# Expert dispatch rewritten from a row scatter into slots to a gather by an inverted slot-to-token table, with the semaphores, DRAM buffer and queues that serve it

A Trainium2 kernel in raw Bass, reviewed for correctness before it was run.

## The reference

~~~python
import numpy as np
import jax
import jax.numpy as jnp
def _softmax(x, axis=-1):
    return jax.nn.softmax(x, axis=axis)
def _gelu(x):
    return jax.nn.gelu(x, approximate=True)
def _silu(x):
    return jax.nn.silu(x)
def _sigmoid(x):
    return jax.nn.sigmoid(x)
def _layernorm(x, axis=-1, eps=1e-05):
    m = jnp.mean(x, axis=axis, keepdims=True)
    v = jnp.var(x, axis=axis, keepdims=True)
    return (x - m) / jnp.sqrt(v + eps)
def _scatter_add(tgt, idx, src, axis=0):
    return tgt.at[idx].add(src)
def _segment_sum(src, seg, n):
    return jax.ops.segment_sum(src, seg, n)
kernel_name = 'mk_gps_d1_gnn_r8_7d5517'
def setup_inputs(seed: int=0):
    np.random.seed(seed)
    _w = jnp.asarray
    def _rec_inputs():
        import jax
        import jax.numpy as jnp
        _gk = jax.random.key(seed)
        x = -8.776e-05 + 1 * jax.random.normal(jax.random.fold_in(_gk, 1), (1250, 512), jnp.float32)
        src = jax.random.randint(jax.random.fold_in(_gk, 2), (20000,), 0, 1250, jnp.int32)
        dst = jax.random.randint(jax.random.fold_in(_gk, 3), (20000,), 0, 1250, jnp.int32)
        _o = jnp.argsort(dst, stable=True)
        src = src[_o]
        dst = dst[_o]
        return (x, src, dst)
    x, src, dst = _rec_inputs()
    def _L0_gnn_setup():
        import jax, jax.numpy as jnp
        import numpy as np
        N_NODES = 1250
        N_EDGES = 20000
        D = 512
        key = jax.random.key(seed)
        k_h, k_e, k_w1, k_w2 = jax.random.split(key, 4)
        h = jax.random.normal(k_h, (N_NODES, D), dtype=jnp.float32)
        edge_index = jax.random.randint(k_e, (2, N_EDGES), 0, N_NODES, dtype=jnp.int64)
        scale = 1.0 / np.sqrt(D)
        W1 = jax.random.normal(k_w1, (D, D), dtype=jnp.float32) * scale
        b1 = jnp.zeros((D,), dtype=jnp.float32)
        W2 = jax.random.normal(k_w2, (D, D), dtype=jnp.float32) * scale
        b2 = jnp.zeros((D,), dtype=jnp.float32)
        return {'h': h, 'edge_index': edge_index, 'W1': W1, 'b1': b1, 'W2': W2, 'b2': b2}
    _L0_gnn_all = _L0_gnn_setup()
    _L0_gnn_in = {k: v for k, v in _L0_gnn_all.items() if k in ('W1', 'b1', 'W2', 'b2')}
    del _L0_gnn_all
    def _L0_mix_setup():
        import jax, jax.numpy as jnp
        import numpy as np
        NUM_HEADS = 8
        def _reference_tuple_inner(x, Wq, bq, Wk, bk, Wv, bv):
            R, C, E = x.shape
            H = NUM_HEADS
            D = E // H
            q = (x @ Wq.T + bq).reshape(R, C, H, D).transpose(0, 2, 1, 3)
            k = (x @ Wk.T + bk).reshape(R, C, H, D).transpose(0, 2, 1, 3)
            v = (x @ Wv.T + bv).reshape(R, C, H, D).transpose(0, 2, 1, 3)
            q = q.mean(axis=0)
            k = k.mean(axis=0)
            q = jax.nn.softmax(q, axis=-1) * D ** (-0.5)
            k = jax.nn.softmax(k, axis=-2)
            attn_weights = jnp.einsum('hnd,hmd->hnm', q, k)
            context = jnp.einsum('hnd,bhne->bhde', k, v)
            out = jnp.einsum('hnd,bhde->bhne', q, context)
            out = out.transpose(0, 2, 1, 3).reshape(R, C, E)
            return (out, attn_weights)
        key = jax.random.key(seed)
        ks = jax.random.split(key, 7)
        R, C, E = (64, 256, 512)
        x = jax.random.normal(ks[0], (R, C, E), dtype=jnp.float32)
        s = 0.02
        Wq = jax.random.normal(ks[1], (E, E), dtype=jnp.float32) * s
        bq = jax.random.normal(ks[2], (E,), dtype=jnp.float32) * s
        Wk = jax.random.normal(ks[3], (E, E), dtype=jnp.float32) * s
        bk = jax.random.normal(ks[4], (E,), dtype=jnp.float32) * s
        Wv = jax.random.normal(ks[5], (E, E), dtype=jnp.float32) * s
        bv = jax.random.normal(ks[6], (E,), dtype=jnp.float32) * s
        return {'x': x, 'Wq': Wq, 'bq': bq, 'Wk': Wk, 'bk': bk, 'Wv': Wv, 'bv': bv}
    _L0_mix_all = _L0_mix_setup()
    _L0_mix_in = {k: v for k, v in _L0_mix_all.items() if k in ('Wq', 'bq', 'Wk', 'bk', 'Wv', 'bv')}
    del _L0_mix_all
    def _L0_ffn_setup():
        import jax, jax.numpy as jnp
        import numpy as np
        B, S, D, H, E = (4, 1024, 512, 256, 8)
        key = jax.random.key(seed)
        ks = jax.random.split(key, 7)
        scale = 1.0 / np.sqrt(D)
        return {'x': jax.random.normal(ks[0], (B, S, D), dtype=jnp.float32), 'Wg': jax.random.normal(ks[1], (D, E), dtype=jnp.float32) * scale, 'bg': jnp.zeros((E,), dtype=jnp.float32), 'W1': jax.random.normal(ks[2], (E, D, H), dtype=jnp.float32) * scale, 'b1': jnp.zeros((E, H), dtype=jnp.float32), 'W2': jax.random.normal(ks[3], (E, H, D), dtype=jnp.float32) * (1.0 / np.sqrt(H)), 'b2': jnp.zeros((E, D), dtype=jnp.float32)}
    _L0_ffn_all = _L0_ffn_setup()
    _L0_ffn_in = {k: v for k, v in _L0_ffn_all.items() if k in ('Wg', 'bg', 'W1', 'b1', 'W2', 'b2')}
    del _L0_ffn_all
    return {'x': x, 'src': src, 'dst': dst, 'L0_gnn_W1': _L0_gnn_in['W1'], 'L0_gnn_b1': _L0_gnn_in['b1'], 'L0_gnn_W2': _L0_gnn_in['W2'], 'L0_gnn_b2': _L0_gnn_in['b2'], 'L0_mix_Wq': _L0_mix_in['Wq'], 'L0_mix_bq': _L0_mix_in['bq'], 'L0_mix_Wk': _L0_mix_in['Wk'], 'L0_mix_bk': _L0_mix_in['bk'], 'L0_mix_Wv': _L0_mix_in['Wv'], 'L0_mix_bv': _L0_mix_in['bv'], 'L0_ffn_Wg': _L0_ffn_in['Wg'], 'L0_ffn_bg': _L0_ffn_in['bg'], 'L0_ffn_W1': _L0_ffn_in['W1'], 'L0_ffn_b1': _L0_ffn_in['b1'], 'L0_ffn_W2': _L0_ffn_in['W2'], 'L0_ffn_b2': _L0_ffn_in['b2']}
def reference(x, src, dst, L0_gnn_W1, L0_gnn_b1, L0_gnn_W2, L0_gnn_b2, L0_mix_Wq, L0_mix_bq, L0_mix_Wk, L0_mix_bk, L0_mix_Wv, L0_mix_bv, L0_ffn_Wg, L0_ffn_bg, L0_ffn_W1, L0_ffn_b1, L0_ffn_W2, L0_ffn_b2):
    import jax
    import jax.numpy as jnp
    def _L0_gnn_ref(h, edge_index, W1, b1, W2, b2):
        import jax, jax.numpy as jnp
        import numpy as np
        N_NODES = 1250
        N_EDGES = 20000
        D = 512
        send, rec = (edge_index[0], edge_index[1])
        agg = jax.ops.segment_sum(h[send], rec, num_segments=h.shape[0])
        x = h + agg
        x = jax.nn.relu(x @ W1 + b1)
        x = x @ W2 + b2
        return x
    def _L0_mix_ref(x, Wq, bq, Wk, bk, Wv, bv):
        import jax, jax.numpy as jnp
        import numpy as np
        NUM_HEADS = 8
        def _reference_tuple_inner(x, Wq, bq, Wk, bk, Wv, bv):
            R, C, E = x.shape
            H = NUM_HEADS
            D = E // H
            q = (x @ Wq.T + bq).reshape(R, C, H, D).transpose(0, 2, 1, 3)
            k = (x @ Wk.T + bk).reshape(R, C, H, D).transpose(0, 2, 1, 3)
            v = (x @ Wv.T + bv).reshape(R, C, H, D).transpose(0, 2, 1, 3)
            q = q.mean(axis=0)
            k = k.mean(axis=0)
            q = jax.nn.softmax(q, axis=-1) * D ** (-0.5)
            k = jax.nn.softmax(k, axis=-2)
            attn_weights = jnp.einsum('hnd,hmd->hnm', q, k)
            context = jnp.einsum('hnd,bhne->bhde', k, v)
            out = jnp.einsum('hnd,bhde->bhne', q, context)
            out = out.transpose(0, 2, 1, 3).reshape(R, C, E)
            return (out, attn_weights)
        return _reference_tuple_inner(x, Wq, bq, Wk, bk, Wv, bv)[0]
    def _L0_ffn_ref(x, Wg, bg, W1, b1, W2, b2):
        import jax, jax.numpy as jnp
        import numpy as np
        B, S, D, H, E = (4, 1024, 512, 256, 8)
        b, s, d = x.shape
        xf = x.reshape(-1, d)
        logits = xf @ Wg + bg
        scores = jax.nn.softmax(logits, axis=-1)
        top_s, top_i = jax.lax.top_k(scores, 1)
        idx = top_i[:, 0]
        sc = top_s[:, 0]
        n_experts = Wg.shape[1]
        out = jnp.zeros_like(xf)
        for e in range(n_experts):
            h = jax.nn.relu(xf @ W1[e] + b1[e]) @ W2[e] + b2[e]
            out = jnp.where((idx == e)[:, None], h, out)
        out = out * sc[:, None]
        return out.reshape(b, s, d)
    edge_index = jnp.stack([src, dst])
    xn = _layernorm(x, axis=-1)
    x = x + _L0_gnn_ref(xn, edge_index, L0_gnn_W1, L0_gnn_b1, L0_gnn_W2, L0_gnn_b2) + _L0_mix_ref(xn[None], L0_mix_Wq, L0_mix_bq, L0_mix_Wk, L0_mix_bk, L0_mix_Wv, L0_mix_bv)[0]
    x = x + _L0_ffn_ref(_layernorm(x, axis=-1)[None], L0_ffn_Wg, L0_ffn_bg, L0_ffn_W1, L0_ffn_b1, L0_ffn_W2, L0_ffn_b2)[0]
    return x
_drawn_inputs = setup_inputs
def setup_inputs(seed=0):
    import zlib
    import numpy as np
    out = dict(_drawn_inputs(seed))
    spreads = {'L0_gnn_b1': (0.0, 0.306),
     'L0_gnn_b2': (0.0, 0.1),
     'L0_ffn_bg': (0.0, 0.36),
     'L0_ffn_b1': (0.0, 0.8),
     'L0_ffn_b2': (0.0, 0.624)}
    factors = {'L0_mix_Wq': 8.0,
     'L0_mix_bq': 64.0,
     'L0_mix_Wk': 8.0,
     'L0_mix_bk': 64.0,
     'L0_mix_Wv': 8.0,
     'L0_mix_bv': 50.636}
    for name, (base, spread) in spreads.items():
        noise = np.random.default_rng([zlib.crc32(name.encode()), seed]).standard_normal(out[name].shape)
        drawn = base * np.exp(spread * noise) if base else spread * noise
        out[name] = jnp.asarray(drawn.astype(out[name].dtype))
    for name, factor in factors.items():
        out[name] = (out[name] * factor).astype(out[name].dtype)
    return out
~~~

## The kernel before

This version passed the check below.

Parts that the change does not touch are left out, as marked.

~~~python
from contextlib import ExitStack
import numpy as np
import concourse.bass as bass
from concourse import mybir
ALU = mybir.AluOpType
ACT = mybir.ActivationFunctionType
AX = mybir.AxisListType
F32 = mybir.dt.float32
F16 = mybir.dt.float16
I32 = mybir.dt.int32
P = 128
N, D = 1250, 512
T = -(-N // P)
NPAD = T * P
LAST = N - (T - 1) * P
K4 = D // P
HEADS, DH = 8, 64
CH = ((0, 420), (420, 420), (840, 410))
NCH = len(CH)
EDGES = 20000
EC = -(-EDGES // P)
ECP = 256
ECF = 160
WN = 24
KEYS = WN * T
WINDOWS = 54
WCH = 5
PAIRS = WINDOWS * WCH
GATHERS = 3
PG = PAIRS // GATHERS
ATW = WINDOWS * WN
PAD_DST = ATW
WPAIRS = WINDOWS // 2
NE, HID = 8, 256
ET = (N + NE * (P - 1)) // P
SLOTS = ET * P
ROW = D + 4
NO_TOKEN = 1 << 20
WS = 64.0
HS = 0.125
KS = 4096.0
EPS = 1e-5
C_ID, C_THR = 0, P
C_K = C_THR + PAIRS
C_WK = C_K + GATHERS
C_C = C_WK + GATHERS
C_J = C_C + 2
C_TRI = C_J + NE
C_TILE = C_TRI + NE * NE
C_TOK = C_TILE + ET * NE
C_ALL = C_TOK + T
H_IOTA, H_TRI, H_ONE = 0, KEYS, KEYS + P
H_ALL = KEYS + 2 * P
R_BQ, R_BV, R_B2, R_BG = 0, D, 2 * D, 3 * D
R_ALL = 3 * D + NE
B_K, B_G1, B_F1 = 0, K4, 2 * K4
B_ALL = 2 * K4 + 2 * NE
# ... lines 58 to 76 left out
    h[:, H_ONE:H_ONE + P] = 1
    return f, h
def build(nc, x, edges, edge_cols, wk, wq, wv, g1, g2, w1, w2, wg, rows, b2f, cols, cf, ch, out):
    ctx = ExitStack()
    with ctx:
        def sb(name, shape, dt=F32):
            return ctx.enter_context(nc.sbuf_tensor(name, shape, dt))
        def sem(name):
            return ctx.enter_context(nc.semaphore(name))
        slot_rows = nc.dram_tensor("slot_rows", (SLOTS, ROW), F32, kind="Internal").ap()
        AT_W, E_W, KF_W, XT_W = ATW * T // 2, T * D, 2 * NPAD, K4 * NPAD
        one = sb("one", [P, AT_W + E_W + KF_W + XT_W])
        two = sb("two", [P, 2 * XT_W])
        def halves(region, start, words, pattern, **dims):
            w = words // 2
            return [region[:, start + i * w:start + (i + 1) * w].bitcast(F16).rearrange(pattern, **dims)
                    for i in range(2)]
        at = one[:, 0:AT_W].bitcast(F16).rearrange("p (a d) -> p a d", a=T)
        e_nat = halves(one, AT_W, E_W, "p (t n) -> p t n", t=T)
# ... lines 96 to 111 left out
        X = sb("X", [P, T, ROW])
# ... lines 113 to 122 left out
        QR = 4
        qs = [qf[:, s, :] for s in range(2)] + [kf[:, 0, s * D:(s + 1) * D] for s in range(2)]
        YR = 4
# ... lines 126 to 132 left out
        used = [0]
        def sm(n, dt=F32):
            a = small[:, used[0]:used[0] + n]
            used[0] += n
# ... lines 137 to 140 left out
        ps = ctx.enter_context(nc.psum_tensor("ps", [P, 8, 512], F32))
        TB, AB, PB = 0, 2, 4
# ... lines 143 to 146 left out
        GW = GATHERS * P
# ... lines 148 to 163 left out
        wgs = sm(K4 * NE).bitcast(F16).rearrange("p (k s e) -> p k s e", k=K4, s=2)
        lgle = sm(2 * T * NE)
        lg, le = (lgle[:, i * T * NE:(i + 1) * T * NE].rearrange("p (t e) -> p t e", t=T) for i in range(2))
        oh, rk = sm2(T, NE), sm2(T, NE)
        vio = [rk.rearrange("p a b -> p (a b)")[:, 0:WINDOWS]]
        vio += [one[:, AT_W + E_W + K4 * D + WINDOWS * i:AT_W + E_W + K4 * D + WINDOWS * (i + 1)] for i in range(4)]
        ohp = sm((2 * T - 1) * NE // 2).bitcast(F16)
        ohh = ohp[:, (T - 1) * NE:].rearrange("p (t e) -> p t e", t=T)
        valid, lmax, lsum, lpick = sm(T), sm(T), sm(T), sm(T)
        slot_i = sm(T, I32)
        ne_i, tiles, base, ends = sm(NE, I32), sm(NE), sm(NE), sm(NE)
        tri_p = rk.rearrange("p a b -> p (a b)")[:, 0:NE * NE].rearrange("p (a b) -> p a b", a=NE)
        tile_p = lgle[:, 0:ET * NE].rearrange("p (j e) -> p j e", j=ET)
        texp_f, texp = sm(ET), sm(ET, I32)
        fill = qf[:, :, :].rearrange("p s n -> p (s n)")[:, 0:ROW]
        def sems(names):
            return [sem(n) for n in names.split()]
        consts_in, etab_in, rows_in, cols_in, wg_in, b2f_in, pad_zero = sems("consts_in etab_in rows_in cols_in wg_in b2f_in pad_zero")
        x_in, w_in, row_in, out_done = sems("x_in0 x_in1"), sems("w_in0 w_in1"), sems("row_in0 row_in1"), sems("out_done0 out_done1 out_done2 out_done3")
        w_hi, w_lo, wg_hi, wg_lo = sems("w_hi w_lo wg_hi wg_lo")
        ln_step, ln_var, ln_sd, xnf_ok, xnh_ok, xnl_ok = sems("ln_step ln_var ln_sd xnf_ok xnh_ok xnl_ok")
        tr_done, tr_hi, tr_free = sems("tr_done tr_hi tr_free")
        ed_range, ed_before, ed_count, ed_idx, ed_int, ed_key, ed_turned, ed_vio, ed_viotot = sems(
            "ed_range ed_before ed_count ed_idx ed_int ed_key ed_turned ed_vio ed_viotot")
        ed_got = sems("ed_got0 ed_got1 ed_got2")
        vio_ok, flag_ok, oh_zero = sems("vio_ok flag_ok oh_zero")
        oh_ok, cnt_win, cnt_free, at_ok = sems("oh_ok cnt_win cnt_free at_ok")
        gen_in, gen_step, gen_oh, gen_mm, gen_ev = sems("gen_in gen_step gen_oh gen_mm gen_ev")
        pj_done, pj_hi, pj_free = sems("pj_done pj_hi pj_free")
        kf_zero, k_max, k_exp, k_rec, k_norm = sems("kf_zero k_max k_exp k_rec k_norm")
        q_max, q_exp, q_rec, q_norm = sems("q_max q_exp q_rec q_norm")
        xb_ok, ct_zero, ct_f, ct_hi, ct_lo, b1s_ok, r_lo, pads_ok = sems(
            "xb_ok ct_zero ct_f ct_hi ct_lo b1s_ok r_lo pads_ok")
        l2_step, l2_var, l2_sd, xf_ok, gate_done, g_step, g_exp, rank_done = sems(
            "l2_step l2_var l2_sd xf_ok gate_done g_step g_exp rank_done")
        fill_ok, fill_out, tok_ok, slot_ok, sent, texp_ok = sems("fill_ok fill_out tok_ok slot_ok sent texp_ok")
        f_x, f_tr, f_hi, f_xt, f_h, f_hr, f_hf, f_hl, f_y, f_yb, f_out = sems(
            "f_x f_tr f_hi f_xt f_h f_hr f_hf f_hl f_y f_yb f_out")
        J_K, J_Q = 0, NCH * K4
        J_G = J_Q + T
        J_C = J_G + K4
        J_A = J_C + 1
        J_1 = J_A + NCH * K4
        J_2 = J_1 + NCH * K4
        J_END = J_2 + T
        FREE0 = 3
        T_X, T_E = 0, T
        T_Q = T_E + NCH * K4
        T_F = T_Q + T
        ETB = ((0, 4), (4, 4), (8, 2))
        CK, CQ, CG = 0, NCH * K4, NCH * K4 + T
        assert CG + 5 == WPAIRS
        BLOCKS = [(m, c, n0, w) for m in range(K4) for c, (n0, w) in enumerate(CH)]
        WHALVES = 10
# ... lines 218 to 220 left out
        LN_GROUPS = (range(0, 5), range(5, T))
        INV_STEPS = 5
        block = ctx.enter_context(nc.Block())
        @block.sync
        def _(sp):
            sp.dma_start(X[:, 0:5, 0:D], x[0:5 * P, :].rearrange("(t p) n -> p t n", p=P)).then_inc(x_in[0], 16)
            sp.dma_start(X[:, 5:9, 0:D], x[5 * P:9 * P, :].rearrange("(t p) n -> p t n", p=P)).then_inc(x_in[1], 16)
            sp.wait_ge(pad_zero, 1)
            sp.dma_start(X[0:LAST, T - 1, 0:D], x[(T - 1) * P:N, :]).then_inc(x_in[1], 16)
            for i in range(WHALVES):
                if i >= 2:
                    sp.wait_ge(w_lo, i - 1)
                sp.dma_start(stage[:, i % 2, :].rearrange("p (k n) -> p k n", k=2),
                             w_dram[i // 2][:, 2 * (i % 2):2 * (i % 2) + 2, :]).then_inc(w_in[i % 2], 16)
            for first, last, at_ in ((4, 6, 0), (0, 4, 2), (6, 8, 6)):
                with sp.Fori(first, last) as e:
                    sp.wait_ge(w_lo, WHALVES - 1 + 2 * (e - first + at_))
                    sp.dma_start(stage[:, 0, :].rearrange("p (k n) -> p k n", k=K4),
                                 w1[bass.ds(e * D, D), :].rearrange("(k p) n -> p k n", p=P)).then_inc(w_in[0], 16)
                    sp.wait_ge(w_lo, WHALVES + 2 * (e - first + at_))
                    sp.dma_start(stage[:, 1, :].rearrange("p (k n) -> p k n", k=2),
                                 w2[bass.ds(e * HID, HID), :].rearrange("(k p) n -> p k n", p=P)).then_inc(w_in[1], 16)
            sp.wait_ge(pj_done, J_1)
            sp.dma_start(b2b, b2f.partition_broadcast(P)).then_inc(b2f_in, 16)
            sp.wait_ge(sent, 16 * T)
            sp.wait_ge(fill_out, 16)
            sp.wait_ge(pj_free, FREE0 + J_END)
            def slot_row(j, s):
                sp.dma_start(rb[:, bass.ds(j, 1), :].rearrange("p o n -> p (o n)"),
                             slot_rows[bass.ds(j * P, P), :]).then_inc(row_in[s], 16)
            slot_row(0, 0)
            slot_row(1, 1)
            with sp.Fori(1, ET // 2) as i:
                for s in range(2):
                    sp.wait_ge(row_in[s], 16 * i)
                    slot_row(2 * i + s, s)
            sp.wait_ge(row_in[0], 16 * (ET // 2))
            slot_row(ET - 1, 0)
        @block.gpsimd
        def _(pool):
            pool.memset(X[:, T - 1, :], 0.0).then_inc(pad_zero, 1)
            pool.memset(fill[:, 0:ROW - 1], 0.0).then_inc(fill_ok, 1)
            pool.memset(fill[:, ROW - 1:ROW].bitcast(I32), NO_TOKEN).then_inc(fill_ok, 1)
            pool.wait_ge(ed_idx, 1)
            for g in range(GATHERS):
                pool.indirect_dma_start(out=got[:, g, :], out_offset=None, in_=edges,
                                        in_offset=bass.IndirectOffsetOnAxis(ap=pidx[0:PG, g:g + 1], axis=0),
                                        bounds_check=ECP - 1, oob_is_err=False).then_inc(ed_got[g], 16)
            for t in range(T):
                pool.wait_ge(xnh_ok, t + 1)
                pool.tensor_tensor(xn[1][:, t, :], xnf[:, t, :], xn[0][:, t, :], ALU.subtract).then_inc(xnl_ok, 1)
            pool.wait_ge(fill_ok, 2)
            pool.dma_start(slot_rows.rearrange("(t p) n -> p t n", p=P),
                           fill.unsqueeze(1).to_broadcast([P, ET, ROW])).then_inc(fill_out, 16)
            for i in range(2):
                pool.memset(ctxt[i][:, :, :], 0.0).then_inc(ct_zero, 1)
            pool.wait_ge(rows_in, 16)
            pool.wait_ge(xnf_ok, T)
            for t in range(T):
                pool.tensor_tensor(X[:, t, 0:D], X[:, t, 0:D], bc[:, R_B2:R_B2 + D], ALU.add).then_inc(xb_ok, 1)
            for t in range(T):
                q = qs[t % QR].rearrange("p (h n) -> p h n", h=HEADS)
                pool.wait_ge(q_rec, t + 1)
                pool.tensor_tensor(q, q, qrec[:, t % 2, :].unsqueeze(2).to_broadcast([P, HEADS, DH]), ALU.mult).then_inc(q_norm, 1)
            pool.wait_ge(slot_ok, 1)
            pool.wait_ge(tok_ok, 4)
            pool.wait_ge(fill_out, 16)
            for t in range(T):
                r = P if t < T - 1 else LAST
                pool.indirect_dma_start(out=slot_rows, out_offset=bass.IndirectOffsetOnAxis(ap=slot_i[0:r, t:t + 1], axis=0),
                                        in_=X[0:r, t, :], in_offset=None, bounds_check=SLOTS - 1, oob_is_err=False).then_inc(sent, 16)
            for j in range(ET):
                pool.wait_ge(f_out, j + 1)
                pool.indirect_dma_start(out=out, out_offset=bass.IndirectOffsetOnAxis(ap=rb[:, j, D + 3:D + 4].bitcast(I32), axis=0),
                                        in_=yf[:, j % YR, :], in_offset=None, bounds_check=N - 1, oob_is_err=False).then_inc(out_done[j % YR], 16)
            for k in range(YR):
                pool.wait_ge(out_done[k], 16 * len(range(k, ET, YR)))
        @block.tensor
        def _(pe):
            def three(o, lhs, rhs, start, stop):
                pe.matmul(o, lhs[0], rhs[0], start=start, stop=False)
                pe.matmul(o, lhs[0], rhs[1], start=False, stop=False)
                return pe.matmul(o, lhs[1], rhs[0], start=False, stop=stop)
# ... lines 304 to 328 left out
            def count_pair(q, b):
                pe.wait_ge(cnt_free, q + 1)
                for h in range(2):
# ... lines 332 to 335 left out
                    mm.then_inc(cnt_win, 1)
            pe.wait_ge(pj_free, FREE0)
            pe.wait_ge(w_lo, 2)
            pe.wait_ge(tr_free, T)
# ... lines 340 to 346 left out
            for m in range(K4):
                for c, (n0, n) in enumerate(CH):
                    pe.wait_ge(pj_free, FREE0 + NCH * m + c - 2)
                    for k in range(K4):
                        mm = three(ps[:, PB + 1 + c, 0:n], [wt[:, WK, s, k, m * P:(m + 1) * P] for s in range(2)],
# ... lines 352 to 360 left out
            def q_rows(t, s):
                pe.wait_ge(pj_free, FREE0 + J_Q + t - 1)
                for k in range(K4):
                    lhs = [xt[h][:, k, bass.ds(t * P, P)] for h in range(2)]
# ... lines 365 to 435 left out
            with pe.Fori(0, K4) as m:
                for c, (n0, n) in enumerate(CH):
                    pe.wait_ge(pj_free, FREE0 + J_1 + NCH * m + c - 1)
                    for k in range(K4):
                        mm = three(ps[:, PB + 1 + c, 0:n], [wt[:, WG1, s, k, bass.ds(m * P, P)] for s in range(2)],
# ... lines 441 to 447 left out
            def rows_2(t):
                s = t % 2
                pe.wait_ge(pj_free, FREE0 + J_2 + t - 1)
                def layer(ks):
                    for k in ks:
# ... lines 453 to 491 left out
            gate(T - 1)
            pe.wait_ge(g_step, 10)
            rk_o = ps[:, AB, 0:T * NE]
            pe.matmul(rk_o, csh[:, H_TRI:H_TRI + P], ohh.rearrange("p t e -> p (t e)"), start=True, stop=False)
            for back in range(1, T):
                pe.matmul(rk_o, onesh, ohp[:, (T - 1 - back) * NE:(2 * T - 1 - back) * NE], start=False, stop=(back == T - 1))
            for t in range(T):
                mm = pe.matmul(ps[:, PB + 3, 0:NE], onesh, ohh[:, t, :], start=(t == 0), stop=(t == T - 1))
            mm.then_inc(rank_done, 1)
            def turn_f(j, s):
                pe.wait_ge(f_x, j + 1)
                for k in range(K4):
                    mm = pe.transpose(ps[:, TB + s, k * P:(k + 1) * P], xff[:, s, k * P:(k + 1) * P], ident)
                mm.then_inc(f_tr, 1)
            def layer1(j, s, e):
                pe.wait_ge(f_xt, j + 1)
                for m in range(2):
                    for k in range(K4):
                        lhs = [ffw[:, bass.ds(e, 1), h, k * HID + m * P:k * HID + (m + 1) * P].rearrange("p o n -> p (o n)") for h in range(2)]
                        mm = three(ps[:, AB + s, m * P:(m + 1) * P], lhs, [xft[s][h][:, k, :] for h in range(2)], k == 0, k == K4 - 1)
                mm.then_inc(f_h, 1)
            def layer2(j, s, e):
# ... lines 514 to 517 left out
                mm.then_inc(f_y, 1)
            pe.wait_ge(texp_ok, 1)
            turn_f(0, 0)
            turn_f(1, 1)
# ... lines 522 to 544 left out
        def _(act):
            act.dma_start(etab, edges.rearrange("(g p) n -> p g n", p=P)[:, :, P:2 * P]).then_inc(etab_in, 16)
            act.dma_start(cst[:, :], cf).then_inc(consts_in, 16)
            act.dma_start(csh[:, :], ch).then_inc(consts_in, 16)
            def xn_tiles(ts):
                for t in ts:
# ... lines 551 to 735 left out
        def _(dve):
# ... lines 737 to 794 left out
            dve.wait_ge(ed_int, 2)
            dve.scalar_tensor_tensor(g_key, got[:, :, P:2 * P], float(T), g_a, ALU.mult, ALU.add).then_inc(ed_int, 1)
            dve.tensor_copy(g_bf, g_b).then_inc(ed_int, 1)
            dve.wait_ge(ed_int, 4)
            for g in range(GATHERS):
                dve.tensor_scalar(g_key[:, g, :], g_key[:, g, :], cst[0:PG, C_WK + g:C_WK + g + 1], None, ALU.subtract).then_inc(ed_key, 1)
            turned_x(LN_GROUPS[0])
            inverse(LN_GROUPS[1], 1, ln_step, ln_var, ln_sd, 25)
# ... lines 803 to 807 left out
            for s in range(2):
                dve.memset(kf[:, s, N:NPAD], 0.0).then_inc(kf_zero, 1)
                dve.memset(ps[:, AB + s, 0:1], 0.0).then_inc(cnt_free, 1)
                dve.memset(ohb[:, s * WCH, 0:2], 0.0).then_inc(cnt_win, 1)
            dve.memset(vioh, 0.0).then_inc(ed_vio, 1)
            dve.memset(ohp, 0.0).then_inc(oh_zero, 1)
# ... lines 814 to 822 left out
            def turned_e(m, b):
                t0, nt = ETB[b]
                dve.wait_ge(tr_hi, T_E + NCH * m + b + 1)
                dve.scalar_tensor_tensor(e_nat[1][:, t0:t0 + nt, m * P:(m + 1) * P],
                                         ps[:, TB + (NCH * m + b) % 2, 0:nt * P].rearrange("p (t n) -> p t n", t=nt), KS,
                                         e_nat[0][:, t0:t0 + nt, m * P:(m + 1) * P], ALU.mult, ALU.subtract).then_inc(tr_free, 1)
            dve.wait_ge(pj_free, FREE0)
            for m in range(K4):
                for c in range(NCH):
                    u = NCH * m + c
                    if c == NCH - 1:
                        dve.wait_ge(pj_free, FREE0 + NCH * m + NCH)
                        dve.tensor_reduce(kmax[:, m:m + 1], kf[:, m % 2, 0:N], AX.X, ALU.max, negate=True).then_inc(k_max, 1)
                    one_hots(u)
# ... lines 837 to 845 left out
                    if u == 6:
                        dve.wait_ge(wg_hi, 1)
                        dve.scalar_tensor_tensor(wgs[:, :, 1, :], wgf, WS, wgs[:, :, 0, :], ALU.mult, ALU.subtract).then_inc(wg_lo, 1)
            def q_first(t, s):
                dve.wait_ge(pj_done, J_Q + t + 1)
                dve.scalar_tensor_tensor(qs[s], ps[:, PB + 1 + s % 2, :], 1 / WS, bc[:, R_BQ:R_BQ + D],
                                         ALU.mult, ALU.add).then_inc(pj_free, 1)
                dve.wait_ge(pj_free, FREE0 + J_Q + t + 1)
                dve.tensor_reduce(qmax[:, s % 2, :], qs[s].rearrange("p (h n) -> p h n", h=HEADS), AX.X, ALU.max,
                                  negate=True).then_inc(q_max, 1)
            def q_second(t, s):
                dve.wait_ge(q_exp, HEADS * t + HEADS)
                dve.reciprocal(qrec[:, s, :], qsum[:, s, :]).then_inc(q_rec, 1)
            def q_turned(t, s):
                dve.wait_ge(tr_hi, T_Q + t + 1)
                dve.tensor_tensor(qt[1][:, :, bass.ds(t * P, P)], ps[:, TB + s, :].rearrange("p (k n) -> p k n", k=K4),
                                  qt[0][:, :, bass.ds(t * P, P)], ALU.subtract).then_inc(tr_free, 1)
            dve.wait_ge(rows_in, 16)
            dve.wait_ge(fill_out, 16)
            q_first(0, 0)
            one_hots(CQ)
            turned_e(K4 - 2, 2)
            turned_e(K4 - 1, 0)
            q_first(1, 1)
            q_second(0, 0)
            one_hots(CQ + 1)
            turned_e(K4 - 1, 1)
            turned_e(K4 - 1, 2)
# ... lines 874 to 882 left out
            VS = 1
            dve.wait_ge(tr_hi, T_Q)
            for g in range(2):
                thr = cst[:, C_THR:C_THR + PAIRS:WCH]
                last, first, dist, sq = vio[1], vio[2], vio[3], vio[4]
                dve.tensor_scalar(last, thr, emax[:, g:g + 1], None, ALU.is_le).then_inc(ed_vio, 1)
                dve.tensor_scalar(first, thr, float(WN - 1), emin[:, g:g + 1], ALU.add, ALU.is_ge).then_inc(ed_vio, 1)
                dve.tensor_scalar(dist, vio[0], -1.0, cst[:, C_C + g:C_C + g + 1], ALU.mult, ALU.add).then_inc(ed_vio, 1)
                dve.wait_ge(ed_vio, VS + 3)
                dve.tensor_scalar(dist, dist, -(WCH - 1) / 2, None, ALU.add).then_inc(ed_vio, 1)
                dve.tensor_tensor(last, last, first, ALU.mult).then_inc(ed_vio, 1)
                dve.wait_ge(ed_vio, VS + 5)
                dve.tensor_tensor(sq, dist, dist, ALU.mult).then_inc(ed_vio, 1)
                dve.wait_ge(ed_vio, VS + 6)
                dve.tensor_scalar(sq, sq, (WCH / 2) ** 2, None, ALU.is_gt).then_inc(ed_vio, 1)
                dve.wait_ge(ed_vio, VS + 7)
                dve.tensor_tensor(sq, sq, last, ALU.mult).then_inc(ed_vio, 1)
# ... lines 900 to 905 left out
            for m in range(K4):
                if m >= 1:
                    one_hots(CG - 2 + 2 * m)
                dve.wait_ge(pj_hi, m + 1)
                dve.scalar_tensor_tensor(gt[1][:, m, :], ps[:, PB + m, :], 1 / KS, gt[0][:, m, :], ALU.mult, ALU.subtract).then_inc(pj_free, 1)
                if m == 0:
                    w_part(5)
                elif CG - 1 + 2 * m < WPAIRS:
                    one_hots(CG - 1 + 2 * m)
            dve.wait_ge(ed_viotot, 1)
            dve.tensor_scalar(flag[0:1, :], ps[0:1, AB, 0:1], 1.0, None, ALU.min).then_inc(flag_ok, 1)
            dve.wait_ge(flag_ok, 1)
            general = dve.value_load(flag[0:1, 0:1], min_val=0, max_val=1)
            with dve.If(general > 0):
                dve.wait_ge(cnt_win, 2 + WINDOWS)
                dve.wait_ge(cnt_free, 2 + WPAIRS)
                dve.memset(ohb[:, 0, :], 0.0).then_inc(gen_mm, 1)
                dve.memset(ps[:, AB, :], 0.0).then_inc(gen_ev, 1)
                dve.wait_ge(gen_mm, 1)
                dve.wait_ge(gen_in, 16)
                dve.tensor_scalar(ge_t[:, 0, :], ge_i[:, 0, :], 7, None, ALU.logical_shift_right).then_inc(gen_step, 1)
                dve.tensor_scalar(ge_t[:, 1, :], ge_i[:, 0, :], P - 1, None, ALU.bitwise_and).then_inc(gen_step, 1)
                dve.wait_ge(gen_step, 2)
                dve.scalar_tensor_tensor(ge_w, ge_i[:, 1, :], float(T), ge_t[:, 0, :], ALU.mult, ALU.add).then_inc(gen_step, 1)
                dve.tensor_copy(ge_b, ge_t[:, 1, :]).then_inc(gen_step, 1)
                with dve.Fori(0, WINDOWS) as w:
                    with dve.Fori(0, EC) as c:
# ... lines 933 to 935 left out
                        dve.tensor_scalar(ohk[:, 0, :], csh[:, H_IOTA:H_IOTA + KEYS], ge_w[:, bass.ds(c, 1)], None,
                                          ALU.is_equal).then_inc(gen_oh, 1)
                    dve.wait_ge(gen_oh, w * EC + EC)
                    dve.tensor_scalar(ge_w, ge_w, float(KEYS), None, ALU.subtract).then_inc(gen_step, 1)
                dve.wait_ge(gen_ev, WINDOWS + 1)
            dve.wait_ge(cnt_free, 2 + WPAIRS)
            for a in range(T):
                dve.tensor_tensor(at[:, a, a * P:(a + 1) * P], at[:, a, a * P:(a + 1) * P], ident, ALU.add).then_inc(at_ok, 1)
            dve.wait_ge(pj_done, J_C + 1)
            for h in range(2):
                r = slice(h * DH, (h + 1) * DH)
                dve.scalar_tensor_tensor(ctxf[r, :, r], ps[r, PB, :].rearrange("p (k n) -> p k n", k=K4)[:, :, r], 1 / WS,
                                         bc[r, R_BV:R_BV + D].rearrange("p (k n) -> p k n", k=K4)[:, :, r], ALU.mult, ALU.add).then_inc(ct_f, 1)
            dve.wait_ge(ct_f, 2)
            dve.memset(nwt[:, 0:1], 0.0).then_inc(pj_free, 1)
            dve.wait_ge(ct_hi, 2)
            for h in range(2):
# ... lines 953 to 955 left out
            def expert_part(h, row, s):
                dve.wait_ge(w_hi, WHALVES + h + 1)
                dve.scalar_tensor_tensor(ffh[:, bass.ds(row, 1), 1, :].rearrange("p o n -> p (o n)"), stage[:, s, :], WS,
                                         ffh[:, bass.ds(row, 1), 0, :].rearrange("p o n -> p (o n)"), ALU.mult, ALU.subtract).then_inc(w_lo, 1)
            for n, (m, c, n0, w) in enumerate(BLOCKS):
                dve.wait_ge(pj_hi, K4 + n + 1)
                dve.scalar_tensor_tensor(xt[1][:, m, n0:n0 + w], ps[:, PB + 1 + c, 0:w], HS, xt[0][:, m, n0:n0 + w],
                                         ALU.mult, ALU.subtract).then_inc(pj_free, 1)
                if n < WHALVES - 6:
                    w_part(6 + n)
# ... lines 966 to 969 left out
            for i in range(2):
                dve.memset(rt[i][:, :, N:NPAD], 0.0).then_inc(pads_ok, 1)
            dve.wait_ge(tr_free, T_F)
            for b in range(2):
                dve.memset(qf[:, b, 0:1], 0.0).then_inc(r_lo, 1)
            with dve.Fori(0, K4 // 2) as i:
                for r in range(2):
                    m = 2 * i + r
                    for c, (n0, n) in enumerate(CH):
                        hi = rt[0][:, bass.ds(m, 1), n0:n0 + n].rearrange("p o n -> p (o n)")
                        lo = rt[1][:, bass.ds(m, 1), n0:n0 + n].rearrange("p o n -> p (o n)")
                        dve.wait_ge(pj_free, FREE0 + J_1 + NCH * m + c + 1)
                        dve.tensor_tensor(lo, qf[:, (NCH * r + c) % 2, 0:n], hi, ALU.subtract).then_inc(r_lo, 1)
                        if c < 2:
                            u = 4 * i + 2 * r + c
                            expert_part(u + 4, u, c)
            dve.tensor_copy(X[:, :, D + 3].bitcast(I32), cst[:, C_TOK:C_TOK + T]).then_inc(tok_ok, 1)
            dve.tensor_scalar(valid, cst[:, C_TOK:C_TOK + T], float(N), None, ALU.is_lt).then_inc(tok_ok, 1)
            def normalised(g):
                inverse(range(2 * g, 2 * g + 2), g, l2_step, l2_var, l2_sd, 4 * (g + 1) + INV_STEPS * g)
                for t in range(2 * g, 2 * g + 2):
                    if t >= 2:
                        dve.wait_ge(tr_done, T_F + t - 1)
                    dve.tensor_scalar(qf[:, t % 2, :], X[:, t, 0:D], mv[:, t, 0:1], rstd[:, t:t + 1], ALU.subtract, ALU.mult).then_inc(xf_ok, 1)
            def turned(g):
                for t in range(2 * g, 2 * g + 2):
                    dve.wait_ge(tr_hi, T_F + t + 1)
                    dve.tensor_tensor(xft[t % 2][1], ps[:, TB + t % 2, :].rearrange("p (k n) -> p k n", k=K4), xft[t % 2][0],
                                      ALU.subtract).then_inc(tr_free, 1)
            dve.wait_ge(xb_ok, T)
            def rows_2(t):
                dve.wait_ge(pj_done, J_2 + t + 1)
                dve.scalar_tensor_tensor(X[:, t, 0:D], ps[:, PB + 1 + t % 2, :], HS, X[:, t, 0:D], ALU.mult, ALU.add).then_inc(pj_free, 1)
            for g in range(T // 2):
                if g < 2:
# ... lines 1005 to 1008 left out
                    turned(g - 2)
                if g >= 1:
                    normalised(g - 1)
                rows_2(2 * g + 1)
                statistics(range(2 * g, 2 * g + 2), lambda t: dve.wait_ge(pj_free, FREE0 + J_2 + t + 1), l2_step, l2_var,
                           (4 + INV_STEPS) * g)
            turned(T // 2 - 2)
            normalised(T // 2 - 1)
            turned(T // 2 - 1)
            dve.tensor_copy(X[:, :, D + 1], rstd).then_inc(tok_ok, 1)
            dve.scalar_tensor_tensor(X[:, :, D], mv[:, :, 0], -1.0, rstd, ALU.mult, ALU.mult).then_inc(tok_ok, 1)
            def step(n):
                dve.wait_ge(g_step, n)
            dve.wait_ge(gate_done, T)
            gp = ps[:, AB + 1, 0:2 * T * NE].rearrange("p (t s e) -> p t s e", t=T, s=2)
            bge = [P, T, NE]
            dve.tensor_scalar(rk, gp[:, :, 0, :], 1 / WS, None, ALU.mult).then_inc(g_step, 1)
            step(1)
            dve.scalar_tensor_tensor(lg, gp[:, :, 1, :], 1 / WS, rk, ALU.mult, ALU.add).then_inc(g_step, 1)
            step(2)
            dve.tensor_tensor(lg, lg, bc[:, R_BG:R_BG + NE].unsqueeze(1).to_broadcast(bge), ALU.add).then_inc(g_step, 1)
            step(3)
            dve.tensor_reduce(lmax, lg, AX.X, ALU.max).then_inc(g_step, 1)
            step(4)
            dve.tensor_tensor(le, lg, lmax.unsqueeze(2).to_broadcast(bge), ALU.subtract).then_inc(g_step, 1)
            dve.tensor_tensor(oh, lg, lmax.unsqueeze(2).to_broadcast(bge), ALU.is_equal).then_inc(g_step, 1)
            step(6)
            dve.tensor_tensor(oh, oh, cst[:, C_J:C_J + NE].unsqueeze(1).to_broadcast(bge), ALU.mult).then_inc(g_step, 1)
            step(7)
            dve.tensor_reduce(lpick, oh, AX.X, ALU.max).then_inc(g_step, 1)
            step(8)
            dve.tensor_tensor(oh, oh, lpick.unsqueeze(2).to_broadcast(bge), ALU.is_equal).then_inc(g_step, 1)
            step(9)
            dve.wait_ge(oh_zero, 1)
            dve.tensor_tensor(ohh, oh, valid.unsqueeze(2).to_broadcast(bge), ALU.mult).then_inc(g_step, 1)
            dve.wait_ge(g_exp, 1)
            dve.tensor_reduce(lsum, le, AX.X, ALU.add).then_inc(g_step, 1)
            step(11)
            dve.reciprocal(X[:, :, D + 2], lsum).then_inc(g_step, 1)
            dve.wait_ge(rank_done, 1)
            dve.tensor_scalar(ne_i, ps[:, PB + 3, 0:NE], float(P - 1), None, ALU.add).then_inc(g_step, 1)
            step(13)
            dve.tensor_scalar(ne_i, ne_i, 7, None, ALU.logical_shift_right).then_inc(g_step, 1)
            step(14)
            dve.tensor_copy(tiles, ne_i).then_inc(g_step, 1)
            step(15)
            dve.tensor_tensor(tri_p, cst[:, C_TRI:C_TRI + NE * NE].rearrange("p (a b) -> p a b", a=NE),
                              tiles.unsqueeze(1).to_broadcast([P, NE, NE]), ALU.mult).then_inc(g_step, 1)
            step(16)
            dve.tensor_reduce(base, tri_p, AX.X, ALU.add).then_inc(g_step, 1)
            step(17)
            dve.scalar_tensor_tensor(rk, base.unsqueeze(1).to_broadcast(bge), float(P),
                                     ps[:, AB, 0:T * NE].rearrange("p (t e) -> p t e", t=T), ALU.mult, ALU.add).then_inc(g_step, 1)
            step(18)
            dve.tensor_tensor(rk, rk, oh, ALU.mult).then_inc(g_step, 1)
            step(19)
            dve.tensor_reduce(lpick, rk, AX.X, ALU.add).then_inc(g_step, 1)
            step(20)
            dve.tensor_copy(slot_i, lpick).then_inc(slot_ok, 1)
            dve.tensor_tensor(ends, base, tiles, ALU.add).then_inc(g_step, 1)
            step(21)
            dve.tensor_tensor(tile_p, cst[:, C_TILE:C_TILE + ET * NE].rearrange("p (j e) -> p j e", j=ET),
                              ends.unsqueeze(1).to_broadcast([P, ET, NE]), ALU.is_ge).then_inc(g_step, 1)
            step(22)
            dve.tensor_reduce(texp_f, tile_p, AX.X, ALU.add).then_inc(g_step, 1)
            step(23)
            dve.tensor_scalar(texp, texp_f, float(NE - 1), None, ALU.min).then_inc(texp_ok, 1)
            def turned_f(j, s):
                dve.wait_ge(f_hi, j + 1)
                dve.tensor_tensor(xft[s][1], ps[:, TB + s, :].rearrange("p (k n) -> p k n", k=K4), xft[s][0], ALU.subtract).then_inc(f_xt, 1)
            held = [dve.alloc_register(f"expert_of_tile_{k}") for k in range(YR)]
            def expert(k):
                return dve.snap(held[k], min_val=0, max_val=NE - 1)
            def relu_f(j, s, k):
                e = expert(k)
                dve.wait_ge(f_hr, 2 * j + 2)
                for m in range(2):
                    dve.tensor_scalar(hidf[:, s, m * P:(m + 1) * P], ps[:, AB + s, m * P:(m + 1) * P], 1 / WS,
                                      bias[:, bass.ds(B_F1 + 2 * e + m, 1)], ALU.mult, ALU.add).then_inc(f_hf, 1)
                dve.wait_ge(f_hf, 2 * j + 2)
                dve.scalar_tensor_tensor(hid[s][1].rearrange("p m n -> p (m n)"), hidf[:, s, :], 0.0,
                                         hid[s][0].rearrange("p m n -> p (m n)"), ALU.max, ALU.subtract).then_inc(f_hl, 1)
            def step_f(j, k, i=None):
                static = isinstance(j, int)
                out_, turn_, relu_ = (not static or 1 <= j, not static or j + 2 < ET, not static or 0 <= j + 1 < ET)
# ... lines 1094 to 1096 left out
                if out_:
# ... lines 1098 to 1100 left out
                    dve.wait_ge(f_y, j)
                    dve.scalar_tensor_tensor(y, ps[:, PB + k % 2, :], 1 / WS, b2b[:, bass.ds(e * D, D)], ALU.mult, ALU.add).then_inc(f_yb, 1)
                if turn_:
                    turned_f(j + 2, (k + 1) % 2)
                if out_:
                    dve.wait_ge(f_yb, j)
                    dve.scalar_tensor_tensor(y, y, rb[:, bass.ds(j - 1, 1), D + 2],
                                             rb[:, bass.ds(j - 1, 1), 0:D].rearrange("p o n -> p (o n)"), ALU.mult, ALU.add).then_inc(f_out, 1)
                if relu_:
                    relu_f(j + 1, k % 2, (k + 2) % YR)
            dve.wait_ge(texp_ok, 1)
            dve.wait_ge(b2f_in, 16)
            dve.wait_ge(w_lo, WHALVES + 2 * NE)
# ... lines 1114 to 1121 left out
def kernel(x, src, dst, L0_gnn_W1, L0_gnn_b1, L0_gnn_W2, L0_gnn_b2, L0_mix_Wq, L0_mix_bq, L0_mix_Wk, L0_mix_bk,
# ... lines 1123 to 1147 left out
    for name, a in arrays.items():
        arrays[name] = a = np.ascontiguousarray(a)
        aps[name] = nc.dram_tensor(name, a.shape, mybir.dt.from_np(a.dtype), kind="ExternalInput").ap()
    out = nc.dram_tensor("out", (N, D), F32, kind="ExternalOutput").ap()
# ... lines 1152 to 1155 left out
~~~

## The change

The old version filled a slot buffer in DRAM with blank rows, scattered every token row to its expert slot and read the slots back. The new version stores the token rows in DRAM in natural order as they are finished. It then inverts the token-to-slot map on chip with two one-hot matrices and one accumulated matmul. Each 128-slot tile is gathered by token number, six tiles ahead of use, and the same numbers drive the final scatter. Empty slots point at the padding row `EMPTY`, which the output bounds check drops.

~~~diff
--- before.py
+++ after.py
@@ -32,11 +32,11 @@
 PAD_DST = ATW
 WPAIRS = WINDOWS // 2
 NE, HID = 8, 256
 ET = (N + NE * (P - 1)) // P
-SLOTS = ET * P
-ROW = D + 4
-NO_TOKEN = 1 << 20
+ROW = D + 3
+AHEAD = 6
+EMPTY = NPAD - 1
 WS = 64.0
 HS = 0.125
 KS = 4096.0
 EPS = 1e-5
@@ -82,9 +82,9 @@
         def sb(name, shape, dt=F32):
             return ctx.enter_context(nc.sbuf_tensor(name, shape, dt))
         def sem(name):
             return ctx.enter_context(nc.semaphore(name))
-        slot_rows = nc.dram_tensor("slot_rows", (SLOTS, ROW), F32, kind="Internal").ap()
+        token_rows = nc.dram_tensor("token_rows", (NPAD, ROW), F32, kind="Internal").ap()
         AT_W, E_W, KF_W, XT_W = ATW * T // 2, T * D, 2 * NPAD, K4 * NPAD
         one = sb("one", [P, AT_W + E_W + KF_W + XT_W])
         two = sb("two", [P, 2 * XT_W])
         def halves(region, start, words, pattern, **dims):
@@ -169,14 +169,18 @@
         vio += [one[:, AT_W + E_W + K4 * D + WINDOWS * i:AT_W + E_W + K4 * D + WINDOWS * (i + 1)] for i in range(4)]
         ohp = sm((2 * T - 1) * NE // 2).bitcast(F16)
         ohh = ohp[:, (T - 1) * NE:].rearrange("p (t e) -> p t e", t=T)
         valid, lmax, lsum, lpick = sm(T), sm(T), sm(T), sm(T)
-        slot_i = sm(T, I32)
+        slot_i, low_i, tile_i = sm(T, I32), sm(T, I32), sm(T, I32)
+        low_h, tile_h = (sm(T).bitcast(F16).rearrange("p (t j) -> p t j", j=2) for _ in range(2))
+        token_h = sm(T // 2).bitcast(F16)
+        slot_low = ohk.rearrange("p a b -> p (a b)")[:, 0:T * P].rearrange("p (t n) -> p t n", t=T)
+        slot_tile = ohb.rearrange("p a b -> p (a b)")[:, 0:T * ET].rearrange("p (t n) -> p t n", t=T)
+        token_i = sm(ET, I32)
         ne_i, tiles, base, ends = sm(NE, I32), sm(NE), sm(NE), sm(NE)
         tri_p = rk.rearrange("p a b -> p (a b)")[:, 0:NE * NE].rearrange("p (a b) -> p a b", a=NE)
         tile_p = lgle[:, 0:ET * NE].rearrange("p (j e) -> p j e", j=ET)
         texp_f, texp = sm(ET), sm(ET, I32)
-        fill = qf[:, :, :].rearrange("p s n -> p (s n)")[:, 0:ROW]
         def sems(names):
             return [sem(n) for n in names.split()]
         consts_in, etab_in, rows_in, cols_in, wg_in, b2f_in, pad_zero = sems("consts_in etab_in rows_in cols_in wg_in b2f_in pad_zero")
         x_in, w_in, row_in, out_done = sems("x_in0 x_in1"), sems("w_in0 w_in1"), sems("row_in0 row_in1"), sems("out_done0 out_done1 out_done2 out_done3")
@@ -195,9 +199,10 @@
         xb_ok, ct_zero, ct_f, ct_hi, ct_lo, b1s_ok, r_lo, pads_ok = sems(
             "xb_ok ct_zero ct_f ct_hi ct_lo b1s_ok r_lo pads_ok")
         l2_step, l2_var, l2_sd, xf_ok, gate_done, g_step, g_exp, rank_done = sems(
             "l2_step l2_var l2_sd xf_ok gate_done g_step g_exp rank_done")
-        fill_ok, fill_out, tok_ok, slot_ok, sent, texp_ok = sems("fill_ok fill_out tok_ok slot_ok sent texp_ok")
+        valid_ok, x2_out, cols_ok, cols_out, inv_ok, inv_done, token_ok, texp_ok = sems(
+            "valid_ok x2_out cols_ok cols_out inv_ok inv_done token_ok texp_ok")
         f_x, f_tr, f_hi, f_xt, f_h, f_hr, f_hf, f_hl, f_y, f_yb, f_out = sems(
             "f_x f_tr f_hi f_xt f_h f_hr f_hf f_hl f_y f_yb f_out")
         J_K, J_Q = 0, NCH * K4
         J_G = J_Q + T
@@ -241,38 +246,26 @@
                     sp.dma_start(stage[:, 1, :].rearrange("p (k n) -> p k n", k=2),
                                  w2[bass.ds(e * HID, HID), :].rearrange("(k p) n -> p k n", p=P)).then_inc(w_in[1], 16)
             sp.wait_ge(pj_done, J_1)
             sp.dma_start(b2b, b2f.partition_broadcast(P)).then_inc(b2f_in, 16)
-            sp.wait_ge(sent, 16 * T)
-            sp.wait_ge(fill_out, 16)
-            sp.wait_ge(pj_free, FREE0 + J_END)
-            def slot_row(j, s):
-                sp.dma_start(rb[:, bass.ds(j, 1), :].rearrange("p o n -> p (o n)"),
-                             slot_rows[bass.ds(j * P, P), :]).then_inc(row_in[s], 16)
-            slot_row(0, 0)
-            slot_row(1, 1)
-            with sp.Fori(1, ET // 2) as i:
-                for s in range(2):
-                    sp.wait_ge(row_in[s], 16 * i)
-                    slot_row(2 * i + s, s)
-            sp.wait_ge(row_in[0], 16 * (ET // 2))
-            slot_row(ET - 1, 0)
+            dram_rows = token_rows.rearrange("(t p) n -> p t n", p=P)
+            for t in range(0, T, 2):
+                sp.wait_ge(pj_free, FREE0 + J_2 + t + 2)
+                sp.dma_start(dram_rows[:, t:t + 2, 0:D], X[:, t:t + 2, 0:D]).then_inc(x2_out, 16)
+            sp.wait_ge(cols_ok, 2)
+            sp.wait_ge(g_step, 12)
+            sp.dma_start(dram_rows[:, :, D:ROW], X[:, :, D:ROW]).then_inc(cols_out, 16)
         @block.gpsimd
         def _(pool):
             pool.memset(X[:, T - 1, :], 0.0).then_inc(pad_zero, 1)
-            pool.memset(fill[:, 0:ROW - 1], 0.0).then_inc(fill_ok, 1)
-            pool.memset(fill[:, ROW - 1:ROW].bitcast(I32), NO_TOKEN).then_inc(fill_ok, 1)
             pool.wait_ge(ed_idx, 1)
             for g in range(GATHERS):
                 pool.indirect_dma_start(out=got[:, g, :], out_offset=None, in_=edges,
                                         in_offset=bass.IndirectOffsetOnAxis(ap=pidx[0:PG, g:g + 1], axis=0),
                                         bounds_check=ECP - 1, oob_is_err=False).then_inc(ed_got[g], 16)
             for t in range(T):
                 pool.wait_ge(xnh_ok, t + 1)
                 pool.tensor_tensor(xn[1][:, t, :], xnf[:, t, :], xn[0][:, t, :], ALU.subtract).then_inc(xnl_ok, 1)
-            pool.wait_ge(fill_ok, 2)
-            pool.dma_start(slot_rows.rearrange("(t p) n -> p t n", p=P),
-                           fill.unsqueeze(1).to_broadcast([P, ET, ROW])).then_inc(fill_out, 16)
             for i in range(2):
                 pool.memset(ctxt[i][:, :, :], 0.0).then_inc(ct_zero, 1)
             pool.wait_ge(rows_in, 16)
             pool.wait_ge(xnf_ok, T)
@@ -281,18 +274,24 @@
             for t in range(T):
                 q = qs[t % QR].rearrange("p (h n) -> p h n", h=HEADS)
                 pool.wait_ge(q_rec, t + 1)
                 pool.tensor_tensor(q, q, qrec[:, t % 2, :].unsqueeze(2).to_broadcast([P, HEADS, DH]), ALU.mult).then_inc(q_norm, 1)
-            pool.wait_ge(slot_ok, 1)
-            pool.wait_ge(tok_ok, 4)
-            pool.wait_ge(fill_out, 16)
-            for t in range(T):
-                r = P if t < T - 1 else LAST
-                pool.indirect_dma_start(out=slot_rows, out_offset=bass.IndirectOffsetOnAxis(ap=slot_i[0:r, t:t + 1], axis=0),
-                                        in_=X[0:r, t, :], in_offset=None, bounds_check=SLOTS - 1, oob_is_err=False).then_inc(sent, 16)
+            def gather(j):
+                if j >= 2:
+                    pool.wait_ge(row_in[j % 2], 16 * (j // 2))
+                pool.indirect_dma_start(out=rb[:, j, :], out_offset=None, in_=token_rows,
+                                        in_offset=bass.IndirectOffsetOnAxis(ap=token_i[:, j:j + 1], axis=0),
+                                        bounds_check=NPAD - 1, oob_is_err=False).then_inc(row_in[j % 2], 16)
+            pool.wait_ge(x2_out, 16 * (T // 2))
+            pool.wait_ge(cols_out, 16)
+            pool.wait_ge(token_ok, 1)
+            for j in range(AHEAD):
+                gather(j)
             for j in range(ET):
+                if j + AHEAD < ET:
+                    gather(j + AHEAD)
                 pool.wait_ge(f_out, j + 1)
-                pool.indirect_dma_start(out=out, out_offset=bass.IndirectOffsetOnAxis(ap=rb[:, j, D + 3:D + 4].bitcast(I32), axis=0),
+                pool.indirect_dma_start(out=out, out_offset=bass.IndirectOffsetOnAxis(ap=token_i[:, j:j + 1], axis=0),
                                         in_=yf[:, j % YR, :], in_offset=None, bounds_check=N - 1, oob_is_err=False).then_inc(out_done[j % YR], 16)
             for k in range(YR):
                 pool.wait_ge(out_done[k], 16 * len(range(k, ET, YR)))
         @block.tensor
@@ -497,8 +496,12 @@
                 pe.matmul(rk_o, onesh, ohp[:, (T - 1 - back) * NE:(2 * T - 1 - back) * NE], start=False, stop=(back == T - 1))
             for t in range(T):
                 mm = pe.matmul(ps[:, PB + 3, 0:NE], onesh, ohh[:, t, :], start=(t == 0), stop=(t == T - 1))
             mm.then_inc(rank_done, 1)
+            pe.wait_ge(inv_ok, 3)
+            for t in range(T):
+                mm = pe.matmul(ps[:, PB + 2, 0:ET], slot_low[:, t, :], slot_tile[:, t, :], start=(t == 0), stop=(t == T - 1))
+            mm.then_inc(inv_done, 1)
             def turn_f(j, s):
                 pe.wait_ge(f_x, j + 1)
                 for k in range(K4):
                     mm = pe.transpose(ps[:, TB + s, k * P:(k + 1) * P], xff[:, s, k * P:(k + 1) * P], ident)
@@ -860,9 +863,8 @@
                 dve.wait_ge(tr_hi, T_Q + t + 1)
                 dve.tensor_tensor(qt[1][:, :, bass.ds(t * P, P)], ps[:, TB + s, :].rearrange("p (k n) -> p k n", k=K4),
                                   qt[0][:, :, bass.ds(t * P, P)], ALU.subtract).then_inc(tr_free, 1)
             dve.wait_ge(rows_in, 16)
-            dve.wait_ge(fill_out, 16)
             q_first(0, 0)
             one_hots(CQ)
             turned_e(K4 - 2, 2)
             turned_e(K4 - 1, 0)
@@ -982,10 +984,11 @@
                         dve.tensor_tensor(lo, qf[:, (NCH * r + c) % 2, 0:n], hi, ALU.subtract).then_inc(r_lo, 1)
                         if c < 2:
                             u = 4 * i + 2 * r + c
                             expert_part(u + 4, u, c)
-            dve.tensor_copy(X[:, :, D + 3].bitcast(I32), cst[:, C_TOK:C_TOK + T]).then_inc(tok_ok, 1)
-            dve.tensor_scalar(valid, cst[:, C_TOK:C_TOK + T], float(N), None, ALU.is_lt).then_inc(tok_ok, 1)
+            dve.tensor_scalar(valid, cst[:, C_TOK:C_TOK + T], float(N), None, ALU.is_lt).then_inc(valid_ok, 1)
+            dve.wait_ge(valid_ok, 1)
+            dve.scalar_tensor_tensor(token_h, cst[:, C_TOK:C_TOK + T], float(EMPTY), valid, ALU.subtract, ALU.mult).then_inc(valid_ok, 1)
             def normalised(g):
                 inverse(range(2 * g, 2 * g + 2), g, l2_step, l2_var, l2_sd, 4 * (g + 1) + INV_STEPS * g)
                 for t in range(2 * g, 2 * g + 2):
                     if t >= 2:
@@ -1014,10 +1017,10 @@
                            (4 + INV_STEPS) * g)
             turned(T // 2 - 2)
             normalised(T // 2 - 1)
             turned(T // 2 - 1)
-            dve.tensor_copy(X[:, :, D + 1], rstd).then_inc(tok_ok, 1)
-            dve.scalar_tensor_tensor(X[:, :, D], mv[:, :, 0], -1.0, rstd, ALU.mult, ALU.mult).then_inc(tok_ok, 1)
+            dve.tensor_copy(X[:, :, D + 1], rstd).then_inc(cols_ok, 1)
+            dve.scalar_tensor_tensor(X[:, :, D], mv[:, :, 0], -1.0, rstd, ALU.mult, ALU.mult).then_inc(cols_ok, 1)
             def step(n):
                 dve.wait_ge(g_step, n)
             dve.wait_ge(gate_done, T)
             gp = ps[:, AB + 1, 0:2 * T * NE].rearrange("p (t s e) -> p t s e", t=T, s=2)
@@ -1063,16 +1066,33 @@
             dve.tensor_tensor(rk, rk, oh, ALU.mult).then_inc(g_step, 1)
             step(19)
             dve.tensor_reduce(lpick, rk, AX.X, ALU.add).then_inc(g_step, 1)
             step(20)
-            dve.tensor_copy(slot_i, lpick).then_inc(slot_ok, 1)
+            dve.tensor_copy(slot_i, lpick).then_inc(g_step, 1)
+            step(21)
+            dve.tensor_scalar(tile_i, slot_i, 7, None, ALU.logical_shift_right).then_inc(g_step, 1)
+            dve.tensor_scalar(low_i, slot_i, P - 1, None, ALU.bitwise_and).then_inc(g_step, 1)
+            step(23)
+            dve.tensor_copy(low_h, low_i.unsqueeze(2).to_broadcast([P, T, 2])).then_inc(g_step, 1)
+            dve.tensor_copy(tile_h, tile_i.unsqueeze(2).to_broadcast([P, T, 2])).then_inc(g_step, 1)
+            step(25)
+            iota = csh[:, H_IOTA:H_IOTA + P]
+            dve.tensor_tensor(slot_low.rearrange("p t (n j) -> p t n j", j=2),
+                              iota.rearrange("p (n j) -> p n j", j=2).unsqueeze(1).to_broadcast([P, T, P // 2, 2]),
+                              low_h.unsqueeze(2).to_broadcast([P, T, P // 2, 2]), ALU.is_equal).then_inc(inv_ok, 1)
+            dve.tensor_tensor(slot_tile, iota[:, 0:ET].unsqueeze(1).to_broadcast([P, T, ET]),
+                              tile_h[:, :, 0:1].to_broadcast([P, T, ET]), ALU.is_equal).then_inc(inv_ok, 1)
+            dve.wait_ge(inv_ok, 2)
+            dve.tensor_tensor(slot_tile, slot_tile, token_h.unsqueeze(2).to_broadcast([P, T, ET]), ALU.mult).then_inc(inv_ok, 1)
+            dve.wait_ge(inv_done, 1)
+            dve.tensor_scalar(token_i, ps[:, PB + 2, 0:ET], float(EMPTY), None, ALU.add).then_inc(token_ok, 1)
             dve.tensor_tensor(ends, base, tiles, ALU.add).then_inc(g_step, 1)
-            step(21)
+            step(26)
             dve.tensor_tensor(tile_p, cst[:, C_TILE:C_TILE + ET * NE].rearrange("p (j e) -> p j e", j=ET),
                               ends.unsqueeze(1).to_broadcast([P, ET, NE]), ALU.is_ge).then_inc(g_step, 1)
-            step(22)
+            step(27)
             dve.tensor_reduce(texp_f, tile_p, AX.X, ALU.add).then_inc(g_step, 1)
-            step(23)
+            step(28)
             dve.tensor_scalar(texp, texp_f, float(NE - 1), None, ALU.min).then_inc(texp_ok, 1)
             def turned_f(j, s):
                 dve.wait_ge(f_hi, j + 1)
                 dve.tensor_tensor(xft[s][1], ps[:, TB + s, :].rearrange("p (k n) -> p k n", k=K4), xft[s][0], ALU.subtract).then_inc(f_xt, 1)
~~~

## The check

The check is the build for the chip, then a run in the instruction-level simulator with its race detector on. The run must end, and the outputs must be finite and agree with the reference within bounds. The ways it can end:

A. it passes
B. a data race: two accesses to the same memory (SBUF, PSUM or DRAM) that nothing orders, a PSUM bank conflict among them
C. a semaphore race: a wait that different increments can meet, or an increment or clear that is not ordered with a wait and can change what the wait sees
D. deadlock or hang: instructions wait on each other for ever, whether the build finds the cycle, the simulator stops, or the run times out
E. NaN or inf turns up in an output or on the way
F. wrong values: finite, but they differ from the reference by more than the check allows
G. a read of memory that was never written or still holds another tile's data, or an access out of bounds
H. the build refuses the kernel: no space, an operand or instruction that the hardware rules do not allow, or a check of the builder such as low-precision accumulation
I. the chip stops the program with an error

## The review, before the run

Sizes: T = 10, ET = 17, NPAD = 1280, ROW = 515, EMPTY = 1279.

**Inverse map.** `token_h` is (token − 1279)·valid, so it lies in −1279..−30, or is zero for padding. Fp16 holds these integers exactly, since they are below 2048. `slot_low` is 0/1, and each slot has at most one valid token. The ten accumulating matmuls therefore give token − 1279, or 0 for an empty slot. Adding `float(EMPTY)` gives the token, or 1279. A padding token may share a real slot number, but its weight is zero.

**PSUM.** The matmul uses bank `PB + 2` with start only at t = 0. Its previous user is `rows_2(9)`, also `PB + 1 + 1`, which DVE evicts before it raises `inv_ok`. The rank counts sit in `PB + 3` and `AB`; the later expert outputs use `PB + k % 2`. DVE reads the bank after `inv_done`.

**One-hot storage.** `slot_low` needs 1280 elements of `ohk` and `slot_tile` needs 170 of `ohb`. The old count matmuls are finished, because DVE has passed `cnt_free, 2 + WPAIRS`. Expert-phase data arrives only after `row_in`, which follows `token_ok` and `inv_done`. Any later tenant of that memory is therefore ordered behind the PE reads. The 4-D operands are the partition plus three free dims, which fits a three-dim pattern.

**`g_step` counts.** `slot_i` makes 21, the shift and mask 22 and 23, the two half copies 24 and 25, `ends` 26, `tile_p` 27, `texp_f` 28. The waits 21, 23, 25, 26, 27 and 28 match. SP's wait for 12 is the reciprocal into `X[:, :, D + 2]`; `cols_ok` 2 covers the other two columns. `valid_ok` 2 is never awaited, but DVE waits on its own later increments before reading `token_h`, as the old code did for `valid`.

**DRAM rows.** SP sends two tiles at `pj_free >= FREE0 + J_2 + t + 2`. The visible `rows_2` evictions on DVE suggest that DVE alone raises `pj_free` in that stretch, so the count names the rows. Five stores give `x2_out` 80, the full total the pool waits for, and `cols_out` is 16. All 1280 × 515 words are written. DVE's column writes may overlap stores still reading `0:D`, but the bytes are disjoint. The stores and the column DMA are likewise disjoint in DRAM.

**Gathers.** `rb` was gated by `pj_free` at `J_END`. The last `x2_out` store waits for exactly that value. Each parity semaphore has one gather in flight: gather(j) waits for `16 * (j // 2)`. Indices never exceed 1279. No gather waits for `f_out`, so the pool loop makes no cycle.

**Output.** `bounds_check=N - 1` drops 1279; each valid token is written once. Row 1279 is finite: X's last tile is zeroed at the start, and its padding rows already went through the normalisation and the gate.

**Removed fill.** `fill` lived in `qf`, so `dve.wait_ge(fill_out, 16)` protected only memory that nothing fills now. `q_first` still waits on `pj_done`.

**PE and DVE order.** PE waits `inv_ok` 3 after signalling `rank_done`. DVE needs `rank_done`, raises `inv_ok`, then waits `inv_done`. There is no cycle.

**Least trust.** The allocation from `small` grows by 62 words while its declaration is untouched and not shown. Local aliases such as `tri_p` and `tile_p` hint that space is tight. An overflow or a leftover name would be a build failure. The shapes of `ohk` and `ohb` are inferred from WCH, KEYS and P, and their fp16 type from `csh`.

Chances: A 0.81, B 0.05, C 0.02, D 0.02, E 0.01, F 0.03, G 0.01, H 0.04, I 0.01.

Forecast: A.

## The result

The version passed the check.

## Why

The pass is settled by the run. The reasons below come from the code, and none of the slips described was run.

**The inverse map.** `token_h` holds (token − 1279)·valid, written by `float(EMPTY), valid, ALU.subtract, ALU.mult`. Valid tokens give integers from −1279 to −30, all exact in fp16, and padding tokens give zero. In the matmul, `slot_low[:, t, :]` chooses the output partition and `slot_tile[:, t, :]` the column. Entry (p, j) therefore belongs to slot 128·j + p, which is the column layout that `token_i[:, j:j + 1]` needs. One valid token contributes to each occupied slot. An empty slot sums to zero, and `float(EMPTY), None, ALU.add` turns it into 1279. Without that offset, empty slots would name token 0, and the final scatter would write row 0 many times. Stored differences of magnitude above 2048 would no longer all be exact in fp16.

**Rows into DRAM, then out.** The five stores wait for `pj_free, FREE0 + J_2 + t + 2`, that is FREE0 + J_2 + 2, 4, 6, 8 and 10. The pool waits for `x2_out, 16 * (T // 2)` = 80, the total of all five, so no partial count can meet it. The columns follow `cols_ok` 2 and `g_step` 12; counting the DVE increments puts the reciprocal into `X[:, :, D + 2]` at 12. The pool also waits for `cols_out`. Dropping that wait would leave the gathers unordered against the column store.

**Reuse of `rb`.** The old loads waited for `pj_free, FREE0 + J_END`. The last new store waits for the same value, because J_END = J_2 + T, and the gathers wait for that store to complete. The `token_ok` wait also places them after `inv_done`.

**`row_in`.** Gather j waits for `16 * (j // 2)` on its parity, the same value as the old `slot_row` loop. Even tiles raise 9 increments of 16 and odd tiles 8, as before. The change touches no consumer of `row_in`, and the version before passed. After the three opening waits, `gather` itself waits only for an earlier gather, but in the pool queue it also stands behind the `f_out` waits of earlier tiles. `step_f` calls `turned_f(j + 2, ...)` before it raises `f_out` for tile j − 1, so by the visible code the pool's wait for tile j needs the row of tile j + 3. The look-ahead of six has issued the gathers through tile j + 6 (or the last tile) by then, so this visible dependence closes no cycle.

**`g_step` and the new handshake.** The five new increments move `ends` to 26, `tile_p` to 27 and `texp_f` to 28, and the waits moved with them. Leaving the old `step(21)` before `tile_p` would have let it pass on the `slot_i` increment. PE raises `rank_done` before it waits for `inv_ok` 3. DVE waits for `rank_done` before it raises `inv_ok`, and only then for `inv_done`.

**Bank `PB + 2`.** Its last visible user before the inversion is row tile 9, at `PB + 1 + t % 2`. DVE evicts that tile long before `inv_ok`. The visible expert outputs use `PB + k % 2`, so they do not return to it.

**Removed waits.** The old fill read `qf`, and `dve.wait_ge(fill_out, 16)` stood ahead of the first visible DVE write there. With the fill gone, that reader is gone, and the run showed no other access that needed the wait.

**Not settled by reading.** The size of `small` and the places of `ohk`, `ohb` and `rb` are elided in the listing. The pass shows that the 62 extra words fit and that no conflict over the one-hot memory was found. It does not show how much room remains.

## On a chip

No chip run is shown, so timing, and the dropping of index 1279 by `bounds_check=N - 1` on silicon, stay open. The DVE reads `token_h` without waiting for `valid_ok` 2; the Trainium skill, "VectorE: DVE Perf Modes", reports stale same-engine reads with no semaphore between consecutive operations and says that one intervening operation removes them, and in the code many operations and waits lie between.

## The review in hindsight

The forecast was right. The deciding steps were the count of `g_step` through 28, the total of 80 on `x2_out`, and the match between the last store's wait and the old `J_END` gate on `rb`. It also closed the fp16 question with the range −1279 to −30.

One step claimed too much: "Any later tenant of that memory is therefore ordered behind the PE reads." That follows for the gathered rows and what depends on them. It does not follow for every buffer. `b2b` is loaded after `sp.wait_ge(pj_done, J_1)`, long before the new one-hots are written. Had it shared memory with `ohk` or `ohb`, the inversion would have overwritten live data. The elided declarations would show the sharing; the pass indicates that there is no conflict.

On `row_in` the review checked the producer's waits. The stronger argument was that the new waits equal the old ones and that the change leaves the consumers alone, so the earlier pass carries over to the counts. It does not carry over to the queue order. The review's reason "No gather waits for `f_out`, so the pool loop makes no cycle" left out that gathers and scatters now share the pool queue; the size of the look-ahead matters, since `step_f` needs a later tile before it raises `f_out`.

## What to carry to other kernels

When a scatter is replaced by a gather, list every wait the old path implied, such as a buffer's release or a removed fill, and find which new wait still implies it. Recount every threshold behind an inserted increment. Where several DMAs in flight together share a semaphore, wait for their full total before reading any of their data. When integers travel through fp16, write down their range and what the empty entries decode to.
